# A change to a kernel

A Trainium2 kernel in raw Bass. Each change is traced through the code before it is run; then its result is given, and at the end why.

## The inputs

The reference program's inputs, by name, type and shape:

~~~text
x: float32 [6250, 256]
src: int32 [106250]
dst: int32 [106250]
edge_weight: float32 [106250]
L0_gnn_weight: float32 [256, 256]
L0_gnn_bias: float32 [256]
L1_gnn_W: float32 [256, 256]
L1_gnn_b: float32 [256]
L1_gnn_mag_w: float32 [1, 256]
L1_gnn_mag_b: float32 [1]
L1_gnn_attn_w: float32 [1, 512]
L2_gnn_W: float32 [256, 256]
L2_gnn_a: float32 [1, 512]
L3_gnn_w_neigh: float32 [256, 256]
L3_gnn_w_self: float32 [256, 256]
L3_gnn_b_self: float32 [256]
~~~

## The kernel

This version passes the check below. Parts that the changes do not touch are left out, as marked.

~~~python
from contextlib import ExitStack
import concourse.bass as bass
from concourse import mybir
P = 128
F32 = mybir.dt.float32
BF16 = mybir.dt.bfloat16
I32 = mybir.dt.int32
ALU = mybir.AluOpType
ACT = mybir.ActivationFunctionType
AX = mybir.AxisListType
N, D, E = 6250, 256, 106250
NB = -(-N // P)
TAIL = N - (NB - 1) * P
ET = -(-E // P)
EC = -(-ET // P)
W = D + 3
AUX, AUX2, AUX3 = D, D + 1, D + 2
RING = 16
HALF = RING // 2
S_REAL = ET + NB - 1
ITERS = -(-S_REAL // RING)
S = ITERS * RING
assert S - S_REAL <= 1
SH = S // 2
UN = 7
assert ITERS % 2 == 1
assert NB % UN == 0 and SH <= 512 and TAIL > 96
OUTER = NB // UN
ACC_BANKS = 4
SLOTS = 40
GR = 20
NG = S // GR
TURNS = S // SLOTS
BATCH = 5
HOTS = 10
CMP = 10
SUBS = GR // BATCH
OWN = 4
BIG = 2e30
# ... lines 40 to 46 stand in the diff
GR0 = 16
NG0 = S // GR0
SLOTS0 = 3 * GR0
B0 = GR0 // 2
HOTS0 = 8
X2_ACT = 3 * UN
LAND = 4
assert S % GR0 == 0 and SLOTS0 * W <= NB * D and 4 * OWN <= SLOTS
FAR = 1 << 20
MIN_NORM, LN_EPS = 1e-15, 1e-5
CLIP = 0.99999988079071044921875
MAX_BALL = 1.0 - 1e-5
LAYERS = 4
def gnn_program(nc, x, src, dst, edge_weight, w0, bias0, w1, b1, mag_w, mag_b, attn_w, w2, a2,
                w_neigh, w_self, b_self, out):
    with ExitStack() as ctx:
# ... lines 63 to 65 left out
        def sem(name):
            if name not in sems:
                sems[name] = ctx.enter_context(nc.semaphore(name))
            return sems[name]
        X = sb("X", [P, NB, D])
        H = sb("H", [P, NB, W])
        A = sb("A", [P, NB, W])
        G = sb("G", [P, RING, W])
# ... lines 74 to 85 left out
        iota_part = sb("iota_part", [P, 1])
        ident = sb("ident", [P, P])
        wT = {n: sb(n, [P, 2, w]) for n, w in (("w0T", D + 1), ("w1T", W), ("w2T", D + 2), ("wnT", D), ("wsT", D))}
# ... lines 89 to 93 left out
        bias_1 = wide_rows[:, 0:2, :].rearrange("p j d -> p (j d)")[:, 0:W]
# ... lines 95 to 105 left out
        ring0 = x_flat[:, 0:SLOTS0 * W].rearrange("p (k w) -> p k w", k=SLOTS0)
        ident_b = sb("ident_b", [P, P], BF16)
        tiny = sb("tiny", [P, 8])
        table = nc.dram_tensor("table", [NB * P, W], F32, kind="Internal").ap()
# ... lines 110 to 117 left out
        product = [psum[:, 4 + k, 0:W] for k in range(4)]
        late_turned, late_product = psum[:, 4, 0:D], psum[:, 5, 0:D]
        ncol = {}
        def col(name):
            if name not in ncol:
                ncol[name] = len(ncol)
                assert len(ncol) <= 36
            return cols[:, ncol[name], :]
# ... lines 126 to 128 left out
        a_flat = A[:, :, :].rearrange("p b w -> p (b w)")
        h_flat = H[:, :, :].rearrange("p b w -> p (b w)")
        ring = x_flat[:, 0:SLOTS * W].rearrange("p (k w) -> p k w", k=SLOTS)
        run_max = x_flat[0:GR, SLOTS * W:SLOTS * W + P]
        back_max = x_flat[0:GR, SLOTS * W + P:SLOTS * W + 2 * P]
        assert SLOTS * W + 2 * P <= NB * D
# ... lines 135 to 141 left out
        assert o + 4 * JW <= RING * W
# ... lines 143 to 149 left out
        assert RSW % 2 == 0 and RSW // 2 + GR * P // 2 <= RING * W
        hots = onehot[:, 0:HOTS, :]
        spare = onehot[:, HOTS:, :].rearrange("p k e -> p (k e)")
# ... lines 153 to 163 left out
        e_names = ("dot0", "dot1", "om", "d2", "den", "inv", "sn2", "sn", "clip", "r", "scale", "ln_p", "ln_m", "log")
# ... lines 165 to 195 left out
        assert t0_ <= NB * W and CW % 2 == 0
# ... lines 197 to 217 left out
        ROWS_AT = NB * W - 2 * S - 2
        row_a, row_b = h_flat[0:1, ROWS_AT:ROWS_AT + S + 1], h_flat[0:1, ROWS_AT + S + 1:ROWS_AT + 2 * S + 2]
        FREE = ROWS_AT // W
        assert o <= FREE * W and EC * S + S <= NB * W and X2_ACT <= FREE
        FULL = (ET - 1) // P
        WHOLE = ET - 1 - FULL * P
        REST = E - (ET - 1) * P
# ... lines 225 to 229 left out
        def part(c):
            return range(c * UN, c * UN + UN)
# ... lines 232 to 235 left out
        def sweep(eng, chain, step, then=None):
            with eng.Fori(0, OUTER) as i:
# ... lines 238 to 240 left out
            chain.n += OUTER
# ... lines 242 to 265 left out
        def _(sp):
            def rows_in(name, dram, t):
                sp.dma_start(t[:, 0:FULL, :], dram[0:FULL * P * P].rearrange("(c p e) -> p c e", c=FULL, p=P)).then_inc(sem("edges_in"), 16)
                sp.dma_start(t[0:WHOLE, FULL, :], dram[FULL * P * P:(ET - 1) * P].rearrange("(p e) -> p e", e=P)).then_inc(sem("edges_in"), 16)
                sp.dma_start(t[WHOLE:WHOLE + 1, FULL, 0:REST], dram[(ET - 1) * P:E].rearrange("(p e) -> p e", p=1)).then_inc(sem("edges_in"), 16)
# ... lines 271 to 274 left out
            last_of = dst[P - 1:P - 1 + (ET - 2) * P + 1:P]
            with nc.allow_non_contiguous_dma(reason="one number of each tile"):
                sp.dma_start(prev_i[1:P, 0:1], last_of[0:P - 1].rearrange("(p c) -> p c", c=1)).then_inc(sem("edges_in"), 16)
                for c in range(1, EC):
                    n = min(P, ET - c * P)
# ... lines 280 to 288 left out
            with nc.allow_non_contiguous_dma(reason="a column"):
                sp.dma_start(wT["w1T"][:, :, AUX:AUX + 1], mag_w.rearrange("o (c p) -> p c o", p=P)).then_inc(sem("vectors_in"), 16)
# ... lines 291 to 293 left out
            sp.dma_start(X[0:TAIL, NB - 1, :], x[(NB - 1) * P:N, :]).then_inc(sem("x_in"), 16)
            def store_part(c):
                sp.dma_start(table[c * UN * P:(c + 1) * UN * P, :].rearrange("(b p) w -> p b w", p=P),
                             H[:, c * UN:c * UN + UN, :]).then_inc(sem("table_stored"), 16)
            sp.wait_ge(sem("rows_kept"), 1)
            for c in range(EC):
                n = min(P, S - c * P)
                sp.dma_start(rows_dram[c * P:c * P + n, :], rows_out[0:n, c, :]).then_inc(sem("steps_out"), 16)
                sp.dma_start(cuts_dram[c * P:c * P + n, :], cuts_out[0:n, c, 0:P + 1]).then_inc(sem("steps_out"), 16)
            sp.dma_start(own_dram, own_out).then_inc(sem("steps_out"), 16)
            sp.dma_start(links_dram.rearrange("(o n) s -> o n s", o=1), links_out).then_inc(sem("steps_out"), 16)
            for c in (0, 3, 1, 4, 2, 5, 6):
                if c * UN < X2_ACT:
                    sp.wait_ge(sem("x2_act"), (c + 1) * UN)
                    sp.wait_ge(sem("aux_kept"), 1)
                else:
                    sp.wait_ge(sem("x2_dve"), (c + 1) * UN - X2_ACT)
                store_part(c)
            def keep_x(q, c):
                sp.wait_ge(sem("x_new"), q * NB + c * UN + UN)
# ... lines 314 to 323 stand in the diff
                    sp.wait_ge(sem("rows0_free"), 1)
                else:
                    sp.wait_ge(sem("hot_n"), f - 1)
                sp.dma_start(rows0[:, f % 2, :, :], rows_dram[f * B0:(f + 1) * B0, :].rearrange("(o k) e -> o k e", o=1)
                             .to_broadcast([P, B0, P])).then_inc(sem(f"rows0_in{f % 2}"), 16)
            sp.wait_ge(sem("used"), SLOTS + S)
            sp.wait_ge(sem("x_padded"), 2)
            sp.dma_start(X[:, 0:NB - 1, :], x[0:(NB - 1) * P, :].rearrange("(b p) d -> p b d", p=P)).then_inc(sem("x_in"), 16)
            sp.dma_start(X[0:TAIL, NB - 1, :], x[(NB - 1) * P:N, :]).then_inc(sem("x_in"), 16)
            for c in range(OUTER):
                keep_x(0, c)
            for c in range(OUTER):
                if c < BY_DVE:
# ... lines 337 to 346 left out
            x_back(0)
            for c in range(OUTER):
                keep_x(1, c)
                if c > 1:
                    sp.wait_ge(sem("scores_in"), c - 1)
                    store_part(c - 2)
            for c in range(OUTER - 2, OUTER):
                sp.wait_ge(sem("scores_in"), c + 1)
                store_part(c)
            x_back(1)
            for c in range(OUTER):
# ... lines 358 to 362 left out
            store_part(OUTER - 1)
            sp.wait_ge(sem("x_kept"), 16 * 3 * OUTER)
            for c in range(OUTER):
# ... lines 366 to 369 left out
            for c in range(OUTER - 1):
# ... lines 371 to 373 left out
            c = (OUTER - 1) * UN
            sp.wait_ge(sem("product_kept"), 4 + 4 * NB)
            sp.dma_start(out[c * P:(NB - 1) * P, :].rearrange("(b p) d -> p b d", p=P), H[:, c:NB - 1, 0:D]).then_inc(sem("out_stored"), 16)
            sp.dma_start(out[(NB - 1) * P:N, :], H[0:TAIL, NB - 1, 0:D]).then_inc(sem("out_stored"), 16)
            sp.wait_ge(sem("out_stored"), 16 * (OUTER + 1))
        @block.gpsimd
        def _(pool):
# ... lines 381 to 386 left out
            def gathers_layer0():
                for s in range(S):
                    if s % LAND == 0 and s >= SLOTS0:
                        pool.wait_ge(sem("used"), SLOTS + s + LAND - SLOTS0)
# ... lines 391 to 393 left out
            def gathers(q):
                pool.wait_ge(sem("x_kept"), 16 * OUTER * (q + 1))
                for s in range(S):
                    if s % BATCH == 0:
                        pool.wait_ge(sem("used"), (q + 1) * S + s + BATCH)
                    pool.indirect_dma_start(ring[:, s % SLOTS, :], None, table,
                                            bass.IndirectOffsetOnAxis(src_tab[:, s:s + 1], 0)
                                            ).then_inc(sem(f"batch_in{s // BATCH % (SLOTS // BATCH)}"), 16)
            pool.wait_ge(sem("steps_out"), 16 * (2 * EC + 2))
            pool.memset(A[:, :, :], 0.0).then_inc(sem("sums_zero"), 1)
            pool.wait_ge(sem("table_stored"), 16 * OUTER)
            gathers_layer0()
            for q in range(3):
                pool.wait_ge(sem("table_stored"), 16 * OUTER * (q + 2))
                gathers(q)
        @block.tensor
        def _(pe):
            pe.sem_inc(sem("used"), SLOTS)
            pe.sem_inc(sem("own_done"), 2)
# ... lines 413 to 474 left out
            def sum_step0(s):
                pe.wait_ge(sem("hot_w"), GR + s + 1)
                pe.wait_ge(sem("sum_added"), s + 1)
                pe.matmul(psum[:, s % ACC_BANKS, 0:W], hots0[:, s % HOTS0, :], ring0[:, s % SLOTS0, :],
                          start=True, stop=True).then_inc(sem("used"), 1)
            def sum_step(q, i, k):
                if q < 2:
                    pe.wait_ge(sem("hot_w"), i * SLOTS + ((q + 1) * S + GR + k + 1))
                elif k % BATCH == 0:
                    pe.wait_ge(sem("hot_1"), i * (SLOTS // BATCH) + (k // BATCH + 1))
                    batch_in(pe, q, i, k // BATCH)
                pe.wait_ge(sem("sum_added"), i * SLOTS + ((q + 1) * S + k + 1))
                pe.matmul(psum[:, k % ACC_BANKS, 0:W], hots[:, k % HOTS, :], ring[:, k, :],
                          start=True, stop=True).then_inc(sem("used"), 1)
# ... lines 489 to 505 left out
            def own_batch(q, i, h, m, first):
                vs = blocks_at(mybir.EngineType.PE, i * SLOTS + first * BATCH, BATCH)
# ... lines 508 to 518 left out
            def turn_ends(n):
                pe.wait_ge(sem("ends"), n)
                pe.sem_inc(sem("pe_go"), 1)
                pe.transpose(psum[0:1, 5, 0:GR], run_max[:, P - 1:P], ident[0:GR, 0:GR])
                pe.transpose(psum[0:1, 5, GR:2 * GR], back_max[:, 0:1], ident[0:GR, 0:GR]).then_inc(sem("ends_t"), 1)
            def turn_links(n):
                pe.wait_ge(sem("links"), n)
                pe.sem_inc(sem("pe_go"), 1)
                pe.transpose(psum[0:GR, 6, 0:1], link_in, ident[0:1, 0:1])
                pe.transpose(psum[0:GR, 6, 1:2], link_out, ident[0:1, 0:1]).then_inc(sem("links_t"), 1)
            def turn_maxima(n):
                pe.wait_ge(sem("maxima"), n)
                pe.sem_inc(sem("pe_go"), 1)
                pe.transpose(psum[:, 7, 0:GR], run_max, ident[0:GR, 0:GR]).then_inc(sem("maxima_t"), 1)
            def spread_fade(n):
                pe.wait_ge(sem("fade"), n)
                pe.sem_inc(sem("pe_go"), 1)
# ... lines 536 to 577 left out
            def plain_sums():
                pe.wait_ge(sem("table_stored"), 16 * 4 * OUTER)
                for i in range(TURNS):
                    for k in range(SLOTS):
                        sum_step(2, i, k)
                        b, at = divmod(i * SLOTS + k, LATE)
# ... lines 584 to 588 left out
            transform(0, A, wT["w0T"], D + 1)
            transform(1, H, wT["w1T"], W)
# ... lines 591 to 594 left out
            transform(3, A, wT["wnT"], D)
        @block.scalar
        def _(act):
            chain = Chain(act, "act_step")
            def func(out_, in_, f, **kw):
                kw.setdefault("bias", zero_col[:, 0:1])
                return act.activation(out_, in_, f, **kw)
            act.sem_inc(sem("turned_kept"), 4)
            act.sem_inc(sem("coef_ready"), 2)
# ... lines 604 to 610 left out
            def weigh0(s):
                act.wait_ge(sem("equal_0"), s + 1)
                if s >= HOTS0:
                    act.wait_ge(sem("used"), SLOTS + s - HOTS0 + 1)
                func(hots0[:, s % HOTS0, :], equal0[:, s % GR0, :], ACT.Identity,
                     scale=coef[:, s // GR0 % 2, s % GR0:s % GR0 + 1]).then_inc(sem("hot_w"), 1)
# ... lines 617 to 625 left out
            def edge_logs(g):
                act.wait_ge(sem("sn_clipped"), g + 1)
                func(en("ln_p"), en("clip"), ACT.Ln, bias=tiny[:, 1:2])
                func(en("ln_m"), en("clip"), ACT.Ln, bias=tiny[:, 1:2], scale=-1.0).then_inc(sem("logs"), 1)
# ... lines 630 to 644 left out
            def group_coefs(q, i, h):
                act.wait_ge(sem("z_ready"), i * 2 + (q * NG + h + 1))
                func(cg[h % 2], zg[h % 2], ACT.Exp).then_inc(sem("coef_ready"), 1)
                if q == 0:
                    func(fade, fall, ACT.Exp, bias=zero_col[0:1, 0:1]).then_inc(sem("fade"), 1)
                act.wait_ge(sem("coef_ready"), i * 2 + (q * NG + h + 3))
            def weigh(q, i, t):
                if t % CMP == 0:
                    act.wait_ge(sem("equal_in"), i * (SLOTS // CMP) + (q * (S // CMP) + t // CMP + 1))
                act.wait_ge(sem("used"), i * SLOTS + (SLOTS + (q + 1) * S + t + 1 - HOTS))
                func(hots[:, t % HOTS, :], equal[:, t % GR, :], ACT.Identity,
                     scale=cg[t // GR][:, t % GR:t % GR + 1]).then_inc(sem("hot_w"), 1)
            def dst_rows_in(i, first):
                act.wait_ge(sem("hot_t"), i * (2 * SUBS) + (first + 1))
                act.sem_inc(sem("act_go"), 1)
                m = first % 2
# ... lines 661 to 666 stand in the diff
                    for first in range(SUBS):
                        dst_rows_in(0, first)
                group_coefs(q, 0, 0)
                def turn(i, last):
                    for h in range(2):
                        for k in range(GR):
# ... lines 673 to 678 stand in the diff
                    turn(i, i == TURNS - 1)
            def rstd(n):
                act.wait_ge(sem("var_ready"), n + 1)
                func(col("std"), mv[:, :, 1], ACT.Sqrt, bias=tiny[:, 0:1]).then_inc(sem("std_ready"), 1)
            def norm_first(b):
                func(H[:, b, 0:D], X[:, b, :], ACT.Relu, bias=col("nmr")[:, b:b + 1],
                     scale=col("rstd")[:, b:b + 1]).then_inc(sem("normed_first"), 1)
            def square_first(b):
                act.wait_ge(sem("normed_first"), b + 1)
                if b >= UN:
                    act.wait_ge(sem("x2_act"), b - UN + 1)
                func(vT[:, b % UN, :], H[:, b, 0:D], ACT.Square, accum_out=H[:, b, AUX2:AUX2 + 1]).then_inc(sem("x2_act"), 1)
            def root_part(n, c):
                act.wait_ge(sem("var_part"), (n - 1) * OUTER + c + 1)
                func(part_of(col("std"), c), mv[:, c * UN:c * UN + UN, 1], ACT.Sqrt, bias=tiny[:, 0:1]).then_inc(sem("std_part"), 1)
            def norm_block(n, b):
                if b % UN == 0:
                    act.wait_ge(sem("rstd_part"), (n - 1) * OUTER + b // UN + 1)
                func(H[:, b, 0:D], X[:, b, :], ACT.Relu, bias=col("nmr")[:, b:b + 1],
                     scale=col("rstd")[:, b:b + 1]).then_inc(sem("normed"), 1)
# ... lines 699 to 702 left out
            def norm_and_turn(n, squares=False):
                if n > 1:
                    root_part(n, 0)
                for b in range(NB + 3):
                    if b < NB:
                        norm_block(n, b)
# ... lines 709 to 713 left out
                    if b < NB and b % UN == 3 and b // UN + 1 < OUTER:
                        root_part(n, b // UN + 1)
# ... lines 716 to 730 left out
            func(tiny[:, 3:4], tiny[:, 2:3], ACT.Sqrt).then_inc(sem("value_ready"), 1)
            asked(2)
            func(tiny[:, 4:5], tiny[:, 3:4], ACT.Tanh).then_inc(sem("value_ready"), 1)
# ... lines 734 to 739 left out
            def logs(n, h):
                asked(n)
                func(half("ln_p", h), half("f1", h), ACT.Ln, bias=tiny[:, 1:2])
                func(half("ln_m", h), half("f1", h), ACT.Ln, bias=tiny[:, 1:2], scale=-1.0).then_inc(sem("value_ready"), 1)
# ... lines 744 to 746 left out
            for b in range(NB):
                act.wait_ge(sem("mixed"), b + 1)
                square_block(A[:, b, 0:D], "aa", b, b)
# ... lines 750 to 754 left out
            for b in range(NB + 1):
                if b < NB:
                    act.wait_ge(sem("mixed"), NB + b + 1)
                    square_block(A[:, b, 0:D], "vv", b, NB + b)
# ... lines 759 to 769 left out
            for b in range(NB + 1):
                if b < NB:
                    act.wait_ge(sem("mixed"), 2 * NB + b + 1)
                    func(H[:, b, 0:D], A[:, b, 0:D], ACT.Relu).then_inc(sem("cut"), 1)
# ... lines 774 to 788 left out
            root_part(1, 0)
            tanhs(18, 1, "f1", "f0")
            norm_and_turn(1, squares=True)
            asked(19)
            func(col("f0"), col("f0"), ACT.Sqrt)
            func(col("mag"), H[:, :, AUX], ACT.Sigmoid, bias=mag_b_col[:, 0:1]).then_inc(sem("value_ready"), 1)
            act.wait_ge(sem("scale_ready"), 1)
            for c in range(BY_DVE, OUTER):
                for b in part(c):
                    ins = func(H[:, b, 0:D], H[:, b, 0:D], ACT.Identity, scale=col("t1")[:, b:b + 1])
                ins.then_inc(sem("rows_scaled_act"), 1)
            weighted(0)
            for b in range(SQ_ACT):
                act.wait_ge(sem("combined"), b + 1)
                square_block(A[:, b, 0:D], "aa", b, 4 * NB + b)
            asked(20)
            chain(func(col("f0"), col("f0"), ACT.Sqrt))
# ... lines 806 to 824 stand in the diff
                act.copy(late_v, late_turned).then_inc(sem("late_kept"), 1)
            for b in range(NB):
                keep_turned(3, b)
        @block.vector
        def _(dve):
            chain = Chain(dve, "vec_step")
            ts, tt, stt = dve.tensor_scalar, dve.tensor_tensor, dve.scalar_tensor_tensor
            dve.memset(rows_i["dst"], FAR).then_inc(sem("edges_padded"), 1)
            dve.memset(rows_i["src"], 0).then_inc(sem("edges_padded"), 1)
            dve.memset(rows_f["w"], 0.0).then_inc(sem("edges_padded"), 1)
            chain(dve.memset(prev_i, FAR))
            dve.memset(prev_i[0:1, 0:1], -P).then_inc(sem("edges_padded"), 3)
            chain(dve.memset(X[:, NB - 1, :], 0.0))
            dve.sem_inc(sem("x_padded"), 1)
            chain(dve.memset(zero_col[:, :], 0.0))
            dve.memset(tiny[:, 1:2], 1.0)
            dve.memset(ones_row, 1.0)
            chain(dve.memset(tiny[:, 0:1], LN_EPS))
            dve.sem_inc(sem("small_consts"), 1)
            dve.sem_inc(sem("product_kept"), 4)
            dve.sem_inc(sem("sum_added"), ACC_BANKS)
            dve.sem_inc(sem("hot_w"), GR)
            dve.sem_inc(sem("hot_t"), 2)
            dve.sem_inc(sem("own_taken"), 2)
# ... lines 849 to 855 left out
            dve.tensor_copy(iota_part[:, :], tno_i[:, 0:1])
# ... lines 857 to 865 left out
            for c in range(EC):
                ins = ts(pick[:, c, :], iota_s, t_start[:, c:c + 1], None, ALU.is_ge)
            chain(ins)
            for c in range(EC):
                ins = stt(pick[:, c, :], iota_s, t_end[:, c:c + 1], pick[:, c, :], ALU.is_le, ALU.mult)
# ... lines 871 to 880 left out
            tt(col("t0"), m0, m1, ALU.add)
            tt(col("t1"), v0, v1, ALU.add)
            chain(tt(col("t2"), m0, m1, ALU.subtract))
            ts(mv[:, :, 0], col("t0"), 0.5, None, ALU.mult)
            chain(stt(col("t2"), col("t2"), 0.25, col("t2"), ALU.mult, ALU.mult))
            stt(mv[:, :, 1], col("t1"), 1.0 / D, col("t2"), ALU.mult, ALU.add).then_inc(sem("var_ready"), 1)
            dve.wait_ge(sem("std_ready"), 1)
            chain(dve.reciprocal(col("rstd"), col("std")))
            stt(col("nmr"), mv[:, :, 0], -1.0, col("rstd"), ALU.mult, ALU.mult).then_inc(sem("rstd_ready"), 1)
            dve.wait_ge(sem("tables_summed"), 1)
            for h in range(2):
# ... lines 892 to 896 left out
                chain(tt(iota_s[:, a:z], iota_s[:, a:z], psum[:, 6 + h, 0:SH], ALU.subtract))
                chain(stt(dst_tab[:, a:z], iota_s[:, a:z], -float(P), psum[:, h, 0:SH], ALU.mult, ALU.add))
# ... lines 899 to 901 left out
            chain(ts(iota_s[0:1, :], iota_s[0:1, :], float(NB - 1), None, ALU.min))
# ... lines 903 to 905 left out
            dve.sem_inc(sem("tables_kept"), 1)
# ... lines 907 to 911 left out
            for h in range(2):
                a, z = h * SH, h * SH + SH
                ins = tt(row_b[:, a:z], row_a[:, a:z], dst_tab[0:1, a:z], ALU.subtract)
# ... lines 915 to 934 left out
            dve.sem_inc(sem("rows_kept"), 1)
# ... lines 936 to 940 left out
            def add_sum(q, i, t, at, same=None):
                dve.wait_ge(sem("sum_added"), i * SLOTS + (ACC_BANKS + (q + 1) * S + t))
                dve.wait_ge(sem("used"), i * SLOTS + (SLOTS + (q + 1) * S + t + 1))
                if same is None:
                    same = same_tab[:, bass.ds(i * SLOTS + t, 1)]
                total = blk(A, at, 0, W)
                stt(total, total, same, psum[:, t % ACC_BANKS, 0:W], ALU.mult, ALU.add).then_inc(sem("sum_added"), 1)
            def equals(q, i, t):
                dve.wait_ge(sem("hot_w"), i * SLOTS + ((q + 1) * S + t + CMP))
                compare(equal[:, t % GR:t % GR + CMP, :], i * SLOTS + t, CMP, iota_psum).then_inc(sem("equal_in"), 1)
# ... lines 951 to 967 left out
            dve.memset(H[:, :, AUX], -0.5)
            chain(dve.memset(H[:, :, AUX3], 0.0))
            dve.sem_inc(sem("aux_kept"), 1)
            for b in range(X2_ACT, NB):
# ... lines 972 to 974 left out
                stt(junk[:, b % UN, :], H[:, b, 0:D], 1.0, H[:, b, 0:D], ALU.mult, ALU.mult,
# ... lines 976 to 980 left out
            for j, name in ((AUX2, "at_s"), (AUX3, "at_t")):
                for c in range(2):
                    chain(stt(junk[:, c, :], wT["w1T"][:, c, 0:D], 1.0, wide[name], ALU.mult, ALU.mult,
                              accum_out=wT["w1T"][:, c, j:j + 1]))
                chain(stt(junk[:, 2, :], bias_1[:, 0:D], 1.0, wide[name], ALU.mult, ALU.mult,
                          accum_out=col("rho")[:, j - AUX2:j - AUX2 + 1]))
            dve.memset(bias_1[:, AUX:AUX + 1], 0.0)
            chain(dve.tensor_copy(bias_1[:, AUX2:W], col("rho")[:, 0:2]))
            chain(stt(junk[:, 0, :], wide["bb"], 1.0, wide["bb"], ALU.mult, ALU.mult, accum_out=tiny[:, 2:3]))
            scalar_func(ts(tiny[:, 2:3], tiny[:, 2:3], MIN_NORM ** 2, None, ALU.max))
            scalar_func(dve.reciprocal(tiny[:, 5:6], tiny[:, 3:4]))
            chain(tt(tiny[:, 5:6], tiny[:, 5:6], tiny[:, 4:5], ALU.mult))
            chain(ts(wide["bb"], wide["bb"], tiny[:, 5:6], None, ALU.mult))
            chain(stt(junk[:, 0, :], wide["bb"], 1.0, wide["bb"], ALU.mult, ALU.mult, accum_out=tiny[:, 6:7]))
            for c in range(2):
                chain(stt(junk[:, 1 + c, :], wT["w0T"][:, c, 0:D], 1.0, wide["bb"], ALU.mult, ALU.mult,
                          accum_out=wT["w0T"][:, c, D:D + 1]))
            chain(ts(col("om"), col("x2"), -1.0, 1.0, ALU.mult, ALU.add))
            chain(ts(col("t0"), col("om"), MIN_NORM, None, ALU.max))
            chain(dve.reciprocal(col("t1"), col("t0")))
            chain(ts(col("t1"), col("t1"), 2.0, MIN_NORM, ALU.mult, ALU.max))
            ts(col("hl"), col("t1"), 0.5, None, ALU.mult)
            chain(dve.reciprocal(col("r"), col("t1")))
            chain(ts(col("r"), col("r"), 2.0, None, ALU.mult))
            dve.sem_inc(sem("rows0_free"), 1)
            dve.wait_ge(sem("table_stored"), 16 * OUTER)
            dve.tensor_copy(H[:, :, AUX], col("x2")).then_inc(sem("own_squares"), 1)
            def own_numbers(f):
# ... lines 1009 to 1011 left out
                ts(hot_n[:, f % 2, :, :].rearrange("p k e -> p (k e)"), rows0[:, f % 2, :, :].rearrange("p k e -> p (k e)"),
                   iota_part[:, 0:1], None, ALU.is_equal).then_inc(sem("hot_n"), 1)
            def own_dot(s):
# ... lines 1015 to 1021 left out
                stt(junk0[:, q, k % 2, at:at + D + 1], psum[:, 4 + s % 4, 0:D + 1], 1.0, ring0[:, s % SLOTS0, 0:D + 1],
# ... lines 1023 to 1029 left out
            def edge_distances(g):
# ... lines 1031 to 1036 left out
                chain(stt(en("d2"), en(f"dot{q}"), -2.0, y2, ALU.mult, ALU.add))
                chain(tt(rows_[:, :, AUX3], en("d2"), en("om"), ALU.add))
                chain(tt(en("den"), en("om"), y2, ALU.mult))
                chain(tt(en("den"), rows_[:, :, AUX3], en("den"), ALU.subtract))
                chain(ts(en("inv"), en("den"), MIN_NORM, None, ALU.max))
                chain(dve.reciprocal(en("inv"), en("inv")))
                stt(en("d2"), en("d2"), 0.0, en("inv"), ALU.max, ALU.mult)
                chain(stt(en("den"), en("den"), 0.0, en("inv"), ALU.max, ALU.mult))
                chain(tt(en("den"), en("d2"), en("den"), ALU.mult))
                ts(en("sn2"), en("den"), MIN_NORM ** 2, None, ALU.max).then_inc(sem("sn2"), 1)
            def edge_scales(g):
                dve.wait_ge(sem("sn"), g + 1)
                ts(en("clip"), en("sn"), CLIP, None, ALU.min).then_inc(sem("sn_clipped"), 1)
                chain(dve.reciprocal(en("r"), en("sn")))
                chain(stt(en("r"), en("r"), 0.5, en("inv"), ALU.mult, ALU.mult))
                chain(tt(en("scale"), en("r"), w_tab[:, g * GR0:(g + 1) * GR0], ALU.mult))
            def edge_coefs(g):
                dve.wait_ge(sem("logs"), g + 1)
                chain(tt(en("log"), en("ln_p"), en("ln_m"), ALU.subtract))
                tt(coef[:, g % 2, :], en("log"), en("scale"), ALU.mult).then_inc(sem("coefs"), 1)
# ... lines 1057 to 1077 left out
            dve.wait_ge(sem("sum_added"), ACC_BANKS + S)
            chain(dve.memset(X[:, NB - 1, :], 0.0))
            dve.sem_inc(sem("x_padded"), 1)
            chain(ts(col("t0"), A[:, :, AUX3], -1.0, None, ALU.mult))
            def scale(b, name):
                rows(A, name, b).then_inc(sem("scaled"), 1)
            def mix(q, b, other, name):
                dve.wait_ge(sem("scaled"), q * NB + b + 1)
                stt(A[:, b, 0:D], other, col(name)[:, b:b + 1], A[:, b, 0:D], ALU.mult, ALU.add).then_inc(sem("mixed"), 1)
            def dot(b, left, right, name):
                stt(junk[:, b % UN, :], left, 1.0, right, ALU.mult, ALU.mult,
# ... lines 1089 to 1092 left out
            def mobius(h, x2, y2, xy):
                num1, t1, inv = half("num1", h), half("t1", h), half("inv", h)
                chain(stt(num1, half(xy, h), 2.0, y2, ALU.mult, ALU.add))
                tt(t1, half(x2, h), y2, ALU.mult)
                chain(ts(num1, num1, 1.0, None, ALU.add))
                chain(stt(t1, half(xy, h), 2.0, t1, ALU.mult, ALU.add))
                chain(ts(t1, t1, 1.0, MIN_NORM, ALU.add, ALU.max))
                chain(dve.reciprocal(inv, t1))
            def half_log(h):
                chain(tt(half("t3", h), half("ln_p", h), half("ln_m", h), ALU.subtract))
                chain(ts(half("t3", h), half("t3", h), 0.5, None, ALU.mult))
                chain(dve.reciprocal(half("t4", h), half("f0", h)))
# ... lines 1105 to 1108 left out
            def move_2(h):
                answered()
                chain(tt(half("t1", h), half("f0", h), half("r", h), ALU.mult))
                chain(ts(half("t1", h), half("t1", h), MIN_NORM, None, ALU.max))
                chain(dve.reciprocal(half("t2", h), half("t1", h)))
                ask(tt(half("f0", h), half("t1", h), half("hl", h), ALU.mult))
            def move_3(h):
# ... lines 1116 to 1119 left out
                chain(tt(half("t1", h), half("kk", h), half("kk", h), ALU.mult))
                chain(tt(half("y2", h), half("t1", h), half("aa", h), ALU.mult))
# ... lines 1122 to 1138 left out
            def turn_4(h):
                answered()
                rho, hl = half("rho", h), half("hl", h)
                chain(dve.reciprocal(half("t4", h), half("f2", h)))
                chain(tt(rho, half("f3", h), half("t4", h), ALU.mult))
                chain(tt(half("t1", h), rho, rho, ALU.mult))
                chain(tt(hl, half("t1", h), half("mm", h), ALU.mult))
                chain(tt(half("xy", h), rho, A[:, HALVES[h][0]:HALVES[h][1], AUX], ALU.mult))
                chain(ts(half("y2", h), half("xy", h), 0.0, tiny[:, 6:7], ALU.mult, ALU.add))
# ... lines 1148 to 1162 left out
            def log_4(h):
                answered()
                t1, t2 = half("t1", h), half("t2", h)
                chain(dve.reciprocal(t1, half("f0", h)))
                chain(tt(t1, t1, half("f1", h), ALU.mult))
                chain(tt(t2, t1, half("f0", h), ALU.mult))
                chain(ts(t2, t2, MIN_NORM, None, ALU.max))
                chain(dve.reciprocal(t2, t2))
                tt(t1, t1, half("f2", h), ALU.mult)
                chain(ts(t2, t2, MAX_BALL, 1.0, ALU.mult, ALU.min))
                chain(tt(t1, t1, t2, ALU.mult))
            for j in range(NB + 2):
                if j < NB:
                    scale(j, "om")
                if 0 <= j - 1 < NB:
                    mix(0, j - 1, H[:, j - 1, 0:D], "t0")
                if j >= 2:
                    dve.wait_ge(sem("mixed"), j - 1)
                    dot(j - 2, H[:, j - 2, 0:D], A[:, j - 2, 0:D], "xa")
# ... lines 1182 to 1187 left out
            for j in range(NB + 7):
                if j < NB:
                    scale(j, "be")
                if 0 <= j - 1 < NB:
                    mix(1, j - 1, H[:, j - 1, 0:D], "al")
                if 0 <= j - 6 < NB:
                    keep_product(0, j - 6, A[:, j - 6, 0:D + 1])
                if 0 <= j - 7 < NB:
                    dve.wait_ge(sem("product_kept"), 4 + j - 6)
                    dot(j - 7, A[:, j - 7, 0:D], A[:, j - 7, 0:D], "mm")
# ... lines 1198 to 1211 left out
            for j in range(NB + 2):
                if j < NB:
                    scale(j, "al")
                if 0 <= j - 1 < NB:
                    mix(2, j - 1, wide["bb"], "be")
                if j >= 2:
                    dve.wait_ge(sem("mixed"), 2 * NB + j - 1)
                    dot(j - 2, A[:, j - 2, 0:D], A[:, j - 2, 0:D], "aa")
# ... lines 1220 to 1235 left out
            def block_stats(n, b):
                dve.wait_ge(sem("x_new"), (n - 1) * NB + b + 1)
                dve.bn_stats(out=stats[:, b, 0:6], in_=X[:, b, :]).then_inc(sem("stats"), 1)
            def var_part(n, c):
# ... lines 1240 to 1243 left out
                tt(off, m0, m1, ALU.subtract)
                tt(odd, v0, v1, ALU.add)
                chain(tt(two, m0, m1, ALU.add))
                chain(stt(off, off, 0.25, off, ALU.mult, ALU.mult))
                stt(mv[:, c * UN:c * UN + UN, 1], odd, 1.0 / D, off, ALU.mult, ALU.add).then_inc(sem("var_part"), 1)
            def finish_part(n, c):
                dve.wait_ge(sem("std_part"), (n - 1) * OUTER + c + 1)
                chain(dve.reciprocal(part_of(col("rstd"), c), part_of(col("std"), c)))
                stt(part_of(col("nmr"), c), part_of(col("msum"), c), -0.5, part_of(col("rstd"), c), ALU.mult,
                    ALU.mult).then_inc(sem("rstd_part"), 1)
            def norm_pipe(n, update, evac, part_done):
                for c in range(-2, OUTER):
                    for k in range(UN):
                        if c >= 0:
                            evac(c * UN + k)
                        if c + 2 < OUTER:
                            update((c + 2) * UN + k)
                            if k:
                                block_stats(n, (c + 2) * UN + k - 1)
                        if k == 3 and 0 <= c + 1 < OUTER:
                            finish_part(n, c + 1)
                    if c + 2 < OUTER:
                        block_stats(n, (c + 2) * UN + UN - 1)
# ... lines 1267 to 1269 left out
            def add_to_x(b):
                return stt(X[:, b, :], A[:, b, 0:D], col("t1")[:, b:b + 1], X[:, b, :], ALU.mult,
                           ALU.add).then_inc(sem("x_new"), 1)
            def best_scores(i, h):
                ring_in(0, i, h)
                at = ring[:, h % 2 * GR:h % 2 * GR + GR, :]
                chain(tt(tg, at[:, :, AUX3], not_own[:, bass.ds(i * SLOTS + h * GR, GR)], ALU.add))
# ... lines 1277 to 1283 left out
            def row_links(i, h):
                s0 = i * SLOTS + h * GR
# ... lines 1286 to 1295 left out
                ts(fall, run_row[:, 0:1], peak, 0.0, ALU.subtract, ALU.min)
# ... lines 1297 to 1302 left out
            def softmax_exponents(i, h):
                dve.wait_ge(sem("maxima_t"), i * 2 + (h + 1))
                dve.wait_ge(sem("coef_ready"), i * 2 + (h + 1))
                tt(zg[h % 2], ring[:, h % 2 * GR:h % 2 * GR + GR, AUX2], psum[:, 7, 0:GR],
                   ALU.subtract).then_inc(sem("z_ready"), 1)
            def fade_first(i, h):
                dve.wait_ge(sem("fade_t"), i * 2 + (h + 1))
                chain(stt(fade_1, psum[:, 7, P:P + 1], -1.0, is_first[:, bass.ds(i * 2 + h, 1)], ALU.add, ALU.mult))
                chain(ts(same_g[:, h:h + 1], fade_1, 1.0, same_tab[:, bass.ds(i * SLOTS + h * GR, 1)], ALU.add, ALU.mult))
            def softmax_sums():
# ... lines 1313 to 1321 left out
                def turn(i, last):
                    for h in range(2):
                        at = blocks_at(mybir.EngineType.DVE, i * SLOTS + h * GR, GR)
# ... lines 1325 to 1345 left out
            def split_u():
                dve.memset(u_parts, 0.0)
                parts = u_parts.rearrange("p (b c) -> p c b", c=OWN)[:, :, 0:NB]
                chain(dve.tensor_copy(col("t0"), col("u")))
                for c in range(3):
                    chain(dve.tensor_copy(parts[:, c, :], col("t0")))
                    if c < 2:
                        chain(tt(col("t0"), col("t0"), parts[:, c, :], ALU.subtract))
                dve.sem_inc(sem("u_parts"), 1)
            def turned_hots(i, first):
                dve.wait_ge(sem(f"dst_rows{first % 2}"), i * (16 * SUBS) + 16 * (first // 2 + 1))
                dve.wait_ge(sem("own_done"), i * (2 * SUBS) + (first + 1))
                ts(hot_t[:, first % 2, :, :].rearrange("p k e -> p (k e)"),
                   dst_rows[:, first % 2, :, :].rearrange("p k e -> p (k e)"), iota_part[:, 0:1], None,
                   ALU.is_equal).then_inc(sem("hot_t"), 1)
            def leaky_exponents(i, h):
                ring_in(1, i, h)
                dve.wait_ge(sem("own_done"), i * (2 * SUBS) + (2 + SUBS * (h + 1)))
                dve.tensor_reduce(tg, psum[:, 4 + h % 2, 0:GR * OWN].rearrange("p (k c) -> p k c", c=OWN)[:, :, 0:3], AX.X,
                                  ALU.add).then_inc(sem("own_taken"), 1)
                dve.wait_ge(sem("own_taken"), i * 2 + (h + 3))
                chain(tt(tg, tg, ring[:, h % 2 * GR:h % 2 * GR + GR, AUX2], ALU.add))
# ... lines 1368 to 1374 stand in the diff
                equals(1, 0, 0)
                equals(1, 0, CMP)
                leaky_exponents(0, 0)
                def turn(i, last):
                    for h in range(2):
# ... lines 1380 to 1385 stand in the diff
                                turned_hots(i, SUBS + h * SUBS + k // 4)
                            if k == 2:
                                equals(1, i, (h + 1) * GR)
                            if k == 15:
                                leaky_exponents(i, h + 1)
                            if k == 17:
# ... lines 1392 to 1397 stand in the diff
                    compare(hots[:, j % 2 * BATCH:j % 2 * BATCH + BATCH, :], i * SLOTS + j * BATCH,
                            BATCH, iota_psum).then_inc(sem("hot_1"), 1)
                chain(dve.tensor_copy(iota_psum, iota_node[:, :]))
                ones(0, 0)
                def turn(i, last):
                    for t in range(SLOTS):
                        if t % GR == 0:
                            at = blocks_at(mybir.EngineType.DVE, i * SLOTS + t, GR)
                        if t % BATCH == 0 and not (last and t == SLOTS - BATCH):
                            ones(i, t // BATCH + 1)
                        add_sum(2, i, t, at[t % GR])
                        b, late = divmod(i * SLOTS + t, LATE)
                        if b < NB and late == 14:
# ... lines 1411 to 1416 left out
            def add_hidden(b):
                stt(X[:, b, :], H[:, b, 0:D], col("t1")[:, b:b + 1], X[:, b, :], ALU.mult,
# ... lines 1419 to 1434 left out
            chain(dve.reciprocal(col("t1"), col("f0")))
            chain(stt(col("t1"), col("mag"), 1.5, col("t1"), ALU.mult, ALU.mult))
            dve.sem_inc(sem("scale_ready"), 1)
            dve.memset(H[:, :, AUX], 1.0)
            tt(H[:, :, AUX2], H[:, :, AUX2], col("t1"), ALU.mult)
            chain(tt(H[:, :, AUX3], H[:, :, AUX3], col("t1"), ALU.mult))
            chain(ts(H[:, :, AUX3], H[:, :, AUX3], -1.0, -1e9, ALU.mult, ALU.add))
            for c in range(OUTER):
                if c < BY_DVE:
                    for b in part(c):
                        ins = rows(H, "t1", b)
# ... lines 1446 to 1450 left out
            chain(ts(is_first, psum[:, 7, 2 * P:2 * P + NG], iota_part[:, 0:1], None, ALU.is_equal))
            softmax_sums()
            dve.wait_ge(sem("sum_added"), ACC_BANKS + 2 * S)
            chain(ts(col("t0"), A[:, :, AUX], 1e-10, None, ALU.add))
            chain(dve.reciprocal(col("t0"), col("t0")))
            for b in range(NB):
                stt(A[:, b, 0:D], A[:, b, 0:D], col("t0")[:, b:b + 1], H[:, b, 0:D], ALU.mult, ALU.add).then_inc(sem("combined"), 1)
            dve.wait_ge(sem("combined"), NB)
            for b in range(SQ_ACT, NB):
                ins = stt(junk[:, b % UN, :], A[:, b, 0:D], 1.0, A[:, b, 0:D], ALU.mult, ALU.mult,
# ... lines 1461 to 1464 left out
            for c in range(2):
                for j, name in enumerate(("a_src", "a_dst")):
                    chain(stt(junk[:, 2 * c + j, :], wT["w2T"][:, c, 0:D], 1.0, wide[name], ALU.mult, ALU.mult,
                              accum_out=wT["w2T"][:, c, D + j:D + j + 1]))
            dve.wait_ge(sem("squared"), 4 * NB + SQ_ACT)
            scalar_func(ts(col("f0"), col("aa"), MIN_NORM ** 2, None, ALU.max))
            chain(dve.reciprocal(col("t1"), col("f0")))
            chain(tt(col("t1"), col("t1"), col("f1"), ALU.mult))
            chain(tt(col("t2"), col("t1"), col("f0"), ALU.mult))
            ts(col("t3"), col("t2"), 0.95, None, ALU.is_gt)
            chain(ts(col("t4"), col("t2"), 1e-8, None, ALU.add))
            chain(dve.reciprocal(col("t4"), col("t4")))
            chain(ts(col("t4"), col("t4"), 0.95, -1.0, ALU.mult, ALU.add))
# ... lines 1478 to 1521 stand in the diff
                        finish_part(3, f)
            plain_sums()
            dve.wait_ge(sem("sum_added"), ACC_BANKS + 4 * S)
            dve.wait_ge(sem("self_in"), NB)
            chain(ts(col("t0"), A[:, :, AUX], 1.0, None, ALU.max))
            chain(dve.reciprocal(col("t0"), col("t0")))
            for j in range(NB + 4):
                if j < NB:
                    rows(A, "t0", j).then_inc(sem("means"), 1)
                if j >= 4:
                    b = j - 4
                    dve.wait_ge(sem("product"), 3 * NB + b + 1)
                    tt(H[:, b, 0:D], H[:, b, 0:D], product[(3 * NB + b) % 4][:, 0:D], ALU.add).then_inc(sem("product_kept"), 1)
# ... lines 1535 to 1549 left out
~~~

## The check

Each version is built for the chip and then run in the instruction-level simulator with its race detector on. The run must end, and the outputs must be finite and agree with the reference within bounds. A version can fail by a data race, a semaphore race, a deadlock, NaN or inf, wrong values, a read of memory that it has not written, or a refusal by the build. The simulator fills memory that was never written with NaN and refuses most reads of bytes that still belong to an earlier tile.

## Change 1, to the kernel above

~~~diff
--- before.py
+++ after.py
@@ -40,7 +40,9 @@
 LATE = 17
 HALVES = ((0, 28), (28, NB))
 BY_DVE = 5
-FINISH = {(4, 6): (0, 1), (5, 3): (2,), (5, 6): (3,), (6, 3): (4,), (6, 6): (5, 6)}
+FINISH = {(1, 3): (0,), (3, 3): (1, 2), (5, 3): (3, 4), (6, 6): (5, 6)}
+X_LATE = (3, 4, 5)
+ELU_LAG = HOTS + 2
 SQ_ACT = 37
 CW = S + 4
 assert S % SLOTS == 0 and SLOTS == 2 * GR
@@ -314,10 +316,13 @@
                 sp.dma_start(x_dram[c * UN * P:(c + 1) * UN * P, :].rearrange("(b p) d -> p b d", p=P),
                              X[:, c * UN:c * UN + UN, :]).then_inc(sem("x_kept"), 16)
             def x_back(q):
-                sp.wait_ge(sem("used"), SLOTS + (q + 2) * S)
-                for c in range(OUTER):
+                sp.wait_ge(sem("x_kept"), 16 * OUTER * (q + 1))
+                for c in (OUTER - 1, *range(OUTER - 1)):
+                    if c + 1 < OUTER:
+                        slots = min(SLOTS, -(-(c + 1) * UN * D // W))
+                        sp.wait_ge(sem("used"), SLOTS + (q + 2) * S - SLOTS + (slots if c + 2 < OUTER else SLOTS))
                     sp.dma_start(X[:, c * UN:c * UN + UN, :], x_dram[c * UN * P:(c + 1) * UN * P, :].rearrange("(b p) d -> p b d", p=P)
-                                 ).then_inc(sem(f"x_back{min(c, 1)}"), 16)
+                                 ).then_inc(sem(f"x_back{c in X_LATE:d}"), 16)
             sp.wait_ge(sem("steps_out"), 16 * (2 * EC + 2))
             for f in range(S // B0):
                 if f < 2:
@@ -661,6 +666,13 @@
                 act.dma_start(dst_rows[:, m, :, :],
                               rows_dram[bass.ds(i * SLOTS + first * BATCH, BATCH), :].rearrange("(o k) e -> o k e", o=1)
                               .to_broadcast([P, BATCH, P])).then_inc(sem(f"dst_rows{m}"), 16)
+            def elu_parts(b):
+                if b < NB:
+                    act.wait_ge(sem("weights_2"), b + 1)
+                    func(H[:, b, 0:D], A[:, b, 0:D], ACT.Relu, scale=col("t1")[:, b:b + 1]).then_inc(sem("elu_in"), 1)
+                if b:
+                    act.wait_ge(sem("elu_in"), b)
+                    func(H[:, b - 1, 0:D], H[:, b - 1, 0:D], ACT.Exp, scale=-1.0).then_inc(sem("elu_exp"), 1)
             def weighted(q):
                 if q == 1:
                     act.wait_ge(sem("table_stored"), 16 * 3 * OUTER)
@@ -673,6 +685,8 @@
                             if q == 1 and k in (0, 3, 7, 11) and not (last and h):
                                 dst_rows_in(i, SUBS + h * SUBS + (0, 3, 7, 11).index(k))
                             weigh(q, i, h * GR + k)
+                            if q == 1 and i * SLOTS + h * GR + k >= ET + ELU_LAG:
+                                elu_parts(i * SLOTS + h * GR + k - ET - ELU_LAG)
                         if not (last and h):
                             group_coefs(q, i, h + 1)
                 for i in range(TURNS):
@@ -806,19 +820,14 @@
             func(col("f1"), col("f0"), ACT.Tanh).then_inc(sem("value_ready"), 1)
             norm_and_turn(2)
             weighted(1)
-            act.wait_ge(sem("weights_2"), 1)
-            for b in range(NB + 1):
-                if b < NB:
-                    func(H[:, b, 0:D], A[:, b, 0:D], ACT.Relu, scale=col("t1")[:, b:b + 1]).then_inc(sem("elu_in"), 1)
-                if b:
-                    act.wait_ge(sem("elu_in"), b)
-                    func(H[:, b - 1, 0:D], H[:, b - 1, 0:D], ACT.Exp, scale=-1.0).then_inc(sem("elu_exp"), 1)
-            root_part(3, 0)
-            for c in range(OUTER):
-                if c + 1 < OUTER:
-                    root_part(3, c + 1)
-                for b in part(c):
-                    norm_block(3, b)
+            for b in range(S - ET - ELU_LAG, NB + 1):
+                elu_parts(b)
+            for cs in ((0,), (1, 2), (3, 4), (5, 6)):
+                for c in cs:
+                    root_part(3, c)
+                for c in cs:
+                    for b in part(c):
+                        norm_block(3, b)
             for b in range(NB):
                 act.wait_ge(sem("late_turned"), b + 1)
                 act.wait_ge(sem("late_product"), b)
@@ -1368,7 +1377,17 @@
                 chain(ts(cand, tg, -0.2, None, ALU.mult))
                 dve.wait_ge(sem("coef_ready"), i * 2 + (NG + h + 1))
                 stt(zg[h % 2], tg, -1.0, cand, ALU.mult, ALU.min).then_inc(sem("z_ready"), 1)
+            def weight_2(b):
+                dve.reciprocal(col("t1")[:, b:b + 1], A[:, b, AUX:AUX + 1]).then_inc(sem("weights_2"), 1)
+            def weighed(b):
+                dve.wait_ge(sem("elu_in"), b + 1)
+                ts(A[:, b, 0:D], A[:, b, 0:D], col("t1")[:, b:b + 1], 0.0, ALU.mult, ALU.min).then_inc(sem("weighed"), 1)
+            def elu(b):
+                dve.wait_ge(sem("elu_exp"), b + 1)
+                dve.wait_ge(sem("weighed"), b + 1)
+                stt(A[:, b, 0:D], H[:, b, 0:D], -1.0, A[:, b, 0:D], ALU.add, ALU.subtract).then_inc(sem("elu"), 1)
             def scored_sums():
+                chain(ts(tiny[:, 7:8], iota_part[:, :], float(TAIL), None, ALU.is_ge))
                 chain(dve.tensor_copy(iota_psum, iota_node[:, :]))
                 for first in range(SUBS):
                     turned_hots(0, first)
@@ -1380,6 +1399,13 @@
                         at = blocks_at(mybir.EngineType.DVE, i * SLOTS + h * GR, GR)
                         for k in range(GR):
                             add_sum(1, i, h * GR + k, at[k])
+                            done = i * SLOTS + h * GR + k - ET
+                            if 0 <= done < NB - 1:
+                                weight_2(done)
+                            if done >= 5:
+                                weighed(done - 5)
+                            if done >= 6:
+                                elu(done - 6)
                             if last and h:
                                 continue
                             if k in (0, 4, 8, 12):
@@ -1392,6 +1418,7 @@
                                 equals(1, i, (h + 1) * GR + CMP)
                 for i in range(TURNS):
                     turn(i, i == TURNS - 1)
+                dve.wait_ge(sem("sum_added"), ACC_BANKS + 3 * S)
             def plain_sums():
                 def ones(i, j):
                     dve.wait_ge(sem("used"), i * SLOTS + (SLOTS + 3 * S + (j - 1) * BATCH))
@@ -1478,44 +1505,37 @@
             chain(tt(col("t4"), col("t4"), col("t3"), ALU.mult))
             chain(ts(col("t4"), col("t4"), 1.0, None, ALU.add))
             chain(tt(col("t1"), col("t1"), col("t4"), ALU.mult))
+            def x_in_again(q, b):
+                late = b // UN in X_LATE
+                dve.wait_ge(sem(f"x_back{late:d}"), 16 * (q + 1) * (len(X_LATE) if late else OUTER - len(X_LATE)))
             def add_to_x2(b):
-                dve.wait_ge(sem("x_back1" if b >= UN else "x_back0"), 16 * (OUTER - 1) if b >= UN else 16)
+                x_in_again(0, b)
                 add_to_x(b)
             def scores_in(c):
                 dve.wait_ge(sem("product_kept"), 4 + 2 * NB + c * UN + UN)
                 chain(dve.tensor_copy(part_of(col("u"), c), H[:, c * UN:c * UN + UN, AUX]))
-                dve.memset(H[:, c * UN:c * UN + UN, AUX], 1.0).then_inc(sem("scores_in"), 1)
+                dve.memset(H[:, c * UN:c * UN + UN, AUX], -1.0).then_inc(sem("scores_in"), 1)
             norm_pipe(2, add_to_x2, lambda b: keep_product(2, b, H[:, b, 0:D + 2]), scores_in)
             split_u()
             scored_sums()
-            dve.wait_ge(sem("sum_added"), ACC_BANKS + 3 * S)
-            chain(ts(tiny[:, 7:8], iota_part[:, :], float(TAIL), None, ALU.is_ge))
-            chain(tt(A[:, NB - 1, AUX:AUX + 1], A[:, NB - 1, AUX:AUX + 1], tiny[:, 7:8], ALU.add))
-            chain(dve.reciprocal(col("t0"), A[:, :, AUX]))
-            chain(ts(col("t1"), col("t0"), -1.0, None, ALU.mult))
-            dve.sem_inc(sem("weights_2"), 1)
+            chain(tt(A[:, NB - 1, AUX:AUX + 1], A[:, NB - 1, AUX:AUX + 1], tiny[:, 7:8], ALU.subtract))
+            weight_2(NB - 1)
+            dve.wait_ge(sem("table_stored"), 16 * 3 * OUTER)
             dve.memset(H[:, :, AUX:W], 1.0)
-            def weighed(b):
-                dve.wait_ge(sem("elu_in"), b + 1)
-                ts(A[:, b, 0:D], A[:, b, 0:D], 0.0, col("t0")[:, b:b + 1], ALU.max, ALU.mult).then_inc(sem("weighed"), 1)
-            def elu(b):
-                dve.wait_ge(sem("elu_exp"), b + 1)
-                dve.wait_ge(sem("weighed"), b + 1)
-                stt(A[:, b, 0:D], H[:, b, 0:D], -1.0, A[:, b, 0:D], ALU.add, ALU.add).then_inc(sem("elu"), 1)
+            for b in range(S - ET - 5, NB):
+                weighed(b)
+                elu(b - 1)
+            elu(NB - 1)
             def add_elu(b):
-                dve.wait_ge(sem("x_back1" if b >= UN else "x_back0"), 2 * 16 * (OUTER - 1) if b >= UN else 32)
+                x_in_again(1, b)
                 dve.wait_ge(sem("elu"), b + 1)
                 tt(X[:, b, :], X[:, b, :], A[:, b, 0:D], ALU.add).then_inc(sem("x_new"), 1)
-            for j in range(NB + 3):
-                if j < NB:
-                    weighed(j)
-                if 0 <= j - 1 < NB:
-                    elu(j - 1)
-                if 0 <= j - 2 < NB:
-                    add_elu(j - 2)
-                if j >= 3:
-                    c, k = divmod(j - 3, UN)
-                    block_stats(3, j - 3)
+            for b in range(NB + 1):
+                if b < NB:
+                    add_elu(b)
+                if b >= 1:
+                    c, k = divmod(b - 1, UN)
+                    block_stats(3, b - 1)
                     if k == UN - 1:
                         var_part(3, c)
                     for f in FINISH.get((c, k), ()):
~~~

### Trace

1. The diff, hunk by hunk.
- Constants: a new `FINISH`, `X_LATE = (3, 4, 5)`, and `ELU_LAG = HOTS + 2`.
- SP `x_back`: part 6 is loaded first, then parts 0..5, each behind its own `used` count. The semaphore is `x_back0` or `x_back1` by `X_LATE`.
- ACT `elu_parts(b)`: reads A and `t1`, writes H, increments `elu_in` and `elu_exp`.
- ACT `weighted(1)`: calls `elu_parts` after `weigh` once the step reaches `ET + ELU_LAG`.
- ACT after `weighted(1)`: the remaining `elu_parts`, then regrouped `root_part` and `norm_block`.
- DVE: `weight_2`, `weighed` and `elu` move into `scored_sums`. `tiny[:, 7:8]` is made earlier, and the final `sum_added` wait moves inside.
- DVE around it: AUX is -1 instead of 1 in `scores_in`, before it; after it block 48 gets its own weight, then leftovers, `add_elu` and block statistics.

2. Constants. `NB` = 49 and `TAIL` = 106. `ET` = ceil(106250/128) = 831. `S_REAL` = 879, `ITERS` = 55, `S` = 880. `SLOTS` = 40, `GR` = 20, `NG` = 44, `TURNS` = 22. `ELU_LAG` = 12, so ACT begins `elu_parts` at step 843.

3. `x_back`. Does an early load overwrite a ring slot still needed? The ring fills 40*259 = 10360 floats of X. Part 6 starts at 42*256 = 10752, beyond the ring and beyond `back_max`, which ends at 10616. Part 0 covers 1792 floats, so `slots` = 7, and its wait asks for the last turn's first 7 matmuls. Part 4 ends at 8960 and gives 35 slots. Part 5 asks for all 40. A DVE read of the ring's AUX2 column feeds the exponents, the coefficients and `weigh`, which come before those matmuls. Part 6 comes after SP's `x_kept` wait, and for q = 1 after `scores_in` has reached 7, which `norm_pipe` issues past the products of the normed rows. Each round adds 4*16 to `x_back0` and 3*16 to `x_back1`. `x_in_again` waits for exactly 64(q+1) and 48(q+1). This closes.

4. Is block `done` finished when `weight_2(done)` reads it? A step is a tile plus a block index, and tiles end at 830, so for the blocks 0..47 that the loop weighs, block b's last step is at most 830+b. At step 831+b, `add_sum` first waits `sum_added` >= `ACC_BANKS + 2*S + t`, which means every earlier add has completed. The step's own target is block b+1 or later. The `AUX` read is therefore ordered behind its writers. ACT waits `weights_2` >= b+1 before reading `t1`.

5. Index coverage. In the loop `weight_2` takes 0..47, and block 48 follows. `weighed` takes 0..43 inside, then range(44, 49). `elu` takes 0..42 inside, 43..47 in the tail loop, and 48 last. ACT takes 0..36 inside and range(37, 50) after. Each is issued once.

6. Signs. With AUX at -1 the sum is the negated weight total, and the padding term is subtracted, so `t1` is the negated reciprocal. `Relu` of A*t1 gives the positive magnitude of the negative part, as before. `weighed` yields min(A*t1, 0), which is the negated positive part. `elu` computes (H - 1) minus that. The algebra matches the old form.

7. Can the two queues now wait on each other? DVE at step s issues, in this order: `add_sum`, `weight_2(s-831)`, `weighed(s-836)`, `elu(s-837)`, and only then `if last and h: continue` and the `turned_hots`, `equals` and `leaky_exponents` calls. `weighed(b)` waits `elu_in` >= b+1. ACT issues relu b inside `elu_parts(b)`, after `weigh` of step 843+b. With b = s-836, that is step s+7. DVE at step s therefore depends on ACT having passed `weigh(s+7)`.

8. What `weigh(s+7)` needs besides matmuls. Its `used` wait asks for matmuls through s-3. Matmul s-3 waits for adds through s-7, which are long done. The compare masks for the next half come at k = 2 and k = 17, and slots 0..6 of the next half need only the k = 2 call. These close. The coefficients remain. After 20 slots ACT runs `group_coefs(q, i, h + 1)`, which begins with `act.wait_ge(sem("z_ready"), i * 2 + (q * NG + h + 1))`. The matching increment is at the end of `leaky_exponents(i, h+1)`, issued by DVE at `if k == 15`.

9. First trip, s = 836: turn 20, h = 1, k = 16. Step s+7 = 843 is slot 3 of the next half. The k = 15 call of this half has already been issued, so its coefficients can be made. k = 17, 18 and 19 need slots 4, 5 and 6, also available. No block occurs here.

10. Middle trip: turn 21, h = 0, steps 840..859. At k = 12 (s = 852), `weighed(16)` needs relu 16, at ACT step 859, the last slot of this half. That is reachable. At k = 13 (s = 853), done = 22 and `weighed(17)` waits `elu_in` >= 18. Relu 17 sits after `weigh` of step 860, which is turn 21, h = 1, k = 0. Before it, ACT executes `group_coefs(1, 21, 1)`, since `not (last and h)` holds for h = 0. With argument h = 1 its wait is 42 + (44 + 1 + 1) = 88.

11. The `z_ready` count at that moment. Layer q = 0 supplies 44, one per group, consistent with `group_coefs(1, 0, 0)` waiting for 45. Layer q = 1 has supplied `leaky_exponents(0, 0)` and one call per half through half index 41, which makes 43 in all, so the value is 87. The 88th comes from `leaky_exponents(21, 1)`, at k = 15 of turn 21, h = 0, step 855. DVE is held at step 853 by its own `elu_in` wait, and `elu_in` is 17 after relus 0..16.

12. Could another increment free either side? `elu_in` is incremented only in `elu_parts`, whose next call lies behind ACT's `z_ready` wait. `z_ready` for q = 1 is incremented only in `leaky_exponents`, behind DVE's `elu_in` wait. By the Trainium skill's architecture page, each engine has its own instruction stream and synchronizes only through semaphores, and the PSUM page gives ScalarE and VectorE strict FIFO queues. Neither call can be reached past the wait. The cycle closes: DVE at 853 waits for ACT at 860, which waits for DVE at 855.

13. Remaining places. The regrouped norms wait `std_part` and `rstd_part` through `FINISH`: ACT takes roots (0), (1,2), (3,4), (5,6), and DVE finishes in the same groups after the parts' variances. These agree. `H[:, :, AUX:W]` is rewritten after a wait for the third table store, and the Relu and Exp writes touch only columns 0..255. Where some scratch tables lie is left out.

14. Weighing. The printed waits show no earlier race, and the sign change holds. The cycle depends on program order and fixed constants, not on timing, and is met in the second-to-last half of the scored sums on every schedule. Forecast: the version stops there in a deadlock between ScalarE and VectorE.

Verdict before the run: it deadlocks (chance of passing: 3 in 100).

### Result

The version deadlocked.

~~~text
DeadlockException: Deadlock detected!
simulate(): machine quiescent with 6 timeline(s) still parked — deadlock:
  Core 0: DVE waits for ACT, ACT waits for DVE.
  Core 0: DVE is stuck at I-94502 (TensorScalarPtr, kernel.py:1384): elu_in (Sem220) is 4 and must be >= 5. ACT I-52950 (Activation, kernel.py:606) would add 1, but comes 3 instructions after I-52945, where ACT is stuck; 44 more instructions would add to it.
  Core 0: ACT is stuck at I-52945 (EventSemaphore, just before kernel.py:666): hot_t (Sem186) is 174 and must be >= 175. DVE I-94508 (TensorScalarPtr, kernel.py:1367) would add 1, but comes 4 instructions after I-94502, where DVE is stuck; 3 more instructions would add to it.
  Core 0: SP is stuck at I-423 (DMACopy, kernel.py:324): used (Sem116) is 2645 and must be >= 2647. PE I-40464 (Matmult, kernel.py:492) would add 1, but comes 11 instructions after I-107657, where PE is stuck; 914 more instructions would add to it.
  Core 0: PL is stuck at I-8989 (EventSemaphore, just before kernel.py:404): table_stored (Sem110) is 336 and must be >= 448. SP I-439 (DMACopy, kernel.py:298) would add 16, but comes 8 instructions after I-423, where SP is stuck; 6 more instructions would add to it.
  Core 0: PE is stuck at I-107657 (FusedRegOps, just before kernel.py:518): hot_t (Sem186) is 174 and must be >= 175. DVE I-94508 (TensorScalarPtr, kernel.py:1367) would add 1, but comes 4 instructions after I-94502, where DVE is stuck; 3 more instructions would add to it.
~~~

## Trying a fix

The run closes an earlier cycle than step 10's: step 7's seven-step lead is right, but step 8 overlooks `dst_rows_in`. DVE waits in `weighed(4)` at step 840 for `elu_in` 5. ACT has issued relus 0..3, after steps 843..846. At 847, k = 7, `dst_rows_in(21, 6)` asks `hot_t` 21*8 + 7 = 175. The count is 2 + 4 + 21*8 = 174; the next comes from `turned_hots(21, 4)`, behind DVE's wait. PE needs that 175 too; SP and PL are held in consequence. The change's offset 5 set this off. `weighed(b)` must wait only for an ACT step already required by `add_sum`. Lagging both DVE calls by `ELU_LAG` does that and also removes step 10's `z_ready` cycle; shortening ACT's lag instead would tighten its wait on `weights_2`.

~~~diff
--- before.py
+++ after.py
@@ -1403,8 +1403,8 @@
                             if 0 <= done < NB - 1:
                                 weight_2(done)
-                            if done >= 5:
-                                weighed(done - 5)
-                            if done >= 6:
-                                elu(done - 6)
+                            if done >= ELU_LAG:
+                                weighed(done - ELU_LAG)
+                            if done > ELU_LAG:
+                                elu(done - ELU_LAG - 1)
                             if last and h:
                                 continue
@@ -1523,5 +1523,5 @@
             dve.wait_ge(sem("table_stored"), 16 * 3 * OUTER)
             dve.memset(H[:, :, AUX:W], 1.0)
-            for b in range(S - ET - 5, NB):
+            for b in range(S - ET - ELU_LAG, NB):
                 weighed(b)
                 elu(b - 1)
~~~

At DVE step s, relu s-843 and exponent s-844 follow ACT's `weigh(s)`, which `add_sum` at s already needs; their `weights_2` count came at step s-12. Inside the loop `weighed` covers 0..36 and `elu` 0..35; the tail takes 37..48 and 36..48, each once. The remaining risk is a fault hidden behind the deadlock: H is now written during the sums, and the places of some scratch tables are not printed. Chance of passing: 85 in 100.

The patched version passed the check.

The run confirms the `ELU_LAG` offsets and the matching tail together; the patched version was not run on a chip. It cures the fault: the same waits stand later, with no order added. "`weighed(b)` must wait only for an ACT step already required": too strict, since by the printed waits a lag of 8 also breaks both cycles. Fewer calls stay in the loop: `weighed` 37..43 and `elu` 36..42 move to the tail.

## Why change 1 failed

The rule comes from the code: in-order streams that each wait for the other's later increment never proceed. Before the change, DVE first waited for `elu_in` after `scored_sums`, when every `turned_hots` and `leaky_exponents` call had been issued. A chip would hang too, since its engines synchronize only through semaphores, as the Trainium skill's architecture page states (not run).

The trace in hindsight. The outcome was right and the early `weighed` call was found (step 7), but the trace closed the loop on the wrong wait pair.
- Step 8, "The coefficients remain", as if nothing else did: false, though the `used` and mask waits before it do close. ACT's `dst_rows_in` at k in (0, 3, 7, 11) also precedes `weigh` and waits on `hot_t`; it was never traced.
- Step 10, "That is reachable": false. ACT stops at step 847, before relu 4.
- Step 11, "held at step 853" and "`elu_in` is 17": false. DVE is held at 840 and `elu_in` is 4.
- Step 12, "whose next call lies behind ACT's `z_ready` wait": false. At the stop the next call is `elu_parts(4)`, behind the `hot_t` wait. "DVE at 853 waits for ACT at 860" is not the cycle met, so step 14's "is met" is false of it; the cycle met lies in the same half.

The `z_ready` count of 87 against 88 is correct, so by the code a further cycle stood behind the first; no run reached it. The patched version lacks it: DVE wants relu 17 at step 860, after the k = 15 call of step 855.

To carry over. When a wait for another engine is added or moved earlier, list every wait that the other engine meets up to the awaited increment, operand-fetch helpers included. No increment that these waits need, directly or through a third engine, may stand behind the new wait.
